# A change to a kernel

A Trainium2 kernel in raw Bass. Each change is traced through the code before it is run; then its result is given, and at the end why.

## The inputs

From the reference program:

~~~python
kernel_name = 'mk_xattn_ffn_d4_seqx_r4_b090d6'
~~~

The reference program's inputs, by name, type and shape:

~~~text
x: float32 [2, 1024, 256]
ctx_1024: float32 [2, 77, 256]
fside_Bx16xSxS2_0: float32 [2, 16, 1024, 77]
mask_Bx1xS2_ik0: int32 [2, 1, 77]
mask_Bx1xSxS2_bf0: bool [2, 1, 1024, 77]
L0_xattn_Wq: float32 [1024, 256]
L0_xattn_bq: float32 [1024]
L0_xattn_Wk: float32 [1024, 256]
L0_xattn_bk: float32 [1024]
L0_xattn_Wv: float32 [1024, 256]
L0_xattn_bv: float32 [1024]
L0_xattn_Wo: float32 [256, 1024]
L0_xattn_bo: float32 [256]
L0_ffn_W_in: float32 [256, 1024]
L0_ffn_b_in: float32 [1024]
L0_ffn_W_out: float32 [1024, 256]
L0_ffn_b_out: float32 [256]
L1_xattn_Wq: float32 [256, 256]
L1_xattn_Wk: float32 [256, 256]
L1_xattn_Wv: float32 [256, 256]
L1_xattn_Wo: float32 [256, 256]
L1_xattn_W1: float32 [1024, 256]
L1_xattn_b1: float32 [1024]
L1_xattn_W2: float32 [256, 1024]
L1_xattn_b2: float32 [256]
L1_xattn_g1: float32 [256]
L1_xattn_be1: float32 [256]
L1_xattn_g2: float32 [256]
L1_xattn_be2: float32 [256]
L1_ffn_ln1_g: float32 [256]
L1_ffn_ln1_b: float32 [256]
L1_ffn_w_qkv: float32 [256, 768]
L1_ffn_b_qkv: float32 [768]
L1_ffn_w_o: float32 [256, 256]
L1_ffn_b_o: float32 [256]
L1_ffn_ln2_g: float32 [256]
L1_ffn_ln2_b: float32 [256]
L1_ffn_gate_w: float32 [256, 8]
L1_ffn_gate_b: float32 [8]
L1_ffn_W1: float32 [8, 256, 1024]
L1_ffn_b1: float32 [8, 1024]
L1_ffn_W2: float32 [8, 1024, 256]
L1_ffn_b2: float32 [8, 256]
L2_ffn_Wg: float32 [256, 8]
L2_ffn_bg: float32 [8]
L2_ffn_W1: float32 [8, 256, 1024]
L2_ffn_b1: float32 [8, 1024]
L2_ffn_W2: float32 [8, 1024, 256]
L2_ffn_b2: float32 [8, 256]
L3_xattn_wq: float32 [256, 256]
L3_xattn_bq: float32 [256]
L3_xattn_wk: float32 [256, 256]
L3_xattn_bk: float32 [256]
L3_xattn_wv: float32 [256, 256]
L3_xattn_bv: float32 [256]
L3_xattn_wo: float32 [256, 256]
L3_xattn_bo: float32 [256]
L3_ffn_Wr: float32 [256, 8]
L3_ffn_br: float32 [8]
L3_ffn_W1: float32 [8, 256, 1024]
L3_ffn_W2: float32 [8, 1024, 256]
~~~

## The kernel

This version passes the check below. Parts that the changes do not touch are left out, as marked.

~~~python
from contextlib import ExitStack, nullcontext
import concourse.bass as bass
from concourse import mybir
ALU = mybir.AluOpType
ACT = mybir.ActivationFunctionType
F32 = mybir.dt.float32
BF16 = mybir.dt.bfloat16
F16 = mybir.dt.float16
I32 = mybir.dt.int32
U8 = mybir.dt.uint8
AX = mybir.AxisListType.X
P = 128
BATCH, SEQ, D = 2, 1024, 256
TOK = BATCH * SEQ
NT = TOK // P
KD = D // P
KEYS = 77
MAIN = 64
REST = KEYS - MAIN
HEADS, DK = 16, 16
FF = 1024
FB = FF // P
EXPERTS = 8
CH = 512
NCH = TOK // CH
ROW = D + EXPERTS
PLACES = (EXPERTS * NT + 2) * P
RING = 4
# ... lines 29 to 33 left out
class Core:
    def __init__(self, nc, ctx, dram):
# ... lines 36 to 38 left out
        self.rows = sb("x_norm", [P, NT, ROW])
        self.xn = self.rows[:, :, 0:D]
        self.xnT = sb("x_normT", [P, KD, TOK])
# ... lines 42 to 45 left out
        self.ps = ctx.enter_context(nc.psum_tensor("banks", [P, 8, CH], F32))
# ... lines 47 to 49 left out
        self.reloaded, self.reloads = [self.lasting_semaphore(f"reloaded{g}") for g in range(NCH)], 0
# ... lines 51 to 57 left out
    def keep_busy(self, pe, bank, times):
        for _ in range(times):
            pe.matmul(self.ps[:, bank, 0:2 * P], self.ident[:], self.ident[:].unsqueeze(1).broadcast_to([P, 2, P]), start=True, stop=True)
# ... lines 61 to 77 left out
    core.inputs_in = core.lasting_semaphore("inputs_in")
# ... lines 79 to 81 left out
class Loads:
    def __init__(self, core, ctx, name, counter=None):
        self.core, self.ctx, self.name = core, ctx, name
        self.counter, self.total, self.target = core.arrival_counter(counter or name), 0, None
        self.arrived = self.counter[0]
        self.at = {}
    def place(self, n, shape, dt=F32):
        self.at[n] = self.ctx.enter_context(self.core.nc.sbuf_tensor(f"{self.name}_{n}", shape, dt))
        self.total += 16
    def place_at(self, n, ap):
        self.at[n] = ap
# ... lines 93 to 102 left out
def layer_norm(core, name, src, dst, dstT=None, affineT=None, gain=None, shift=None, first=False, fetch=None, arrivals=None):
    nc = core.nc
    with ExitStack() as ctx:
        sb = lambda n, shape, dt=F32: ctx.enter_context(nc.sbuf_tensor(f"{name}_{n}", shape, dt))
        sem = lambda n: core.semaphore(ctx, f"{name}_{n}")
# ... lines 108 to 185 left out
def transpose_tokens(core, name, src, dstT):
    nc = core.nc
    with ExitStack() as ctx:
# ... lines 189 to 205 left out
        def _(act):
            for g in range(NCH):
                act.wait_ge(transposed, 2 * g + 1)
                act.copy(dstT[:, 0, g * CH:(g + 1) * CH], core.ps[:, 2 * g, :]).then_inc(evacuated, 1)
class RoutingConstants:
    def __init__(self, core, ctx):
        self.core, self.dram, self.loads = core, core.dram, Loads(core, ctx, "route")
# ... lines 213 to 217 left out
        self.ones, self.before, self.lanes = sb("ones", [P, P], BF16), sb("before_b", [P, P], BF16), sb("lanes", [P, P], F16)
        self.tiles, self.marked_tiles = sb("tiles", [P, 2 * NT + EXPERTS], F16), sb("marked_tiles", [P, NT], F16)
        self.tokens, self.earlier = sb("tokens", [P, NT], F16), sb("earlier", [P, EXPERTS, EXPERTS])
# ... lines 221 to 223 left out
        self.loads.place_at("before", sb("before", [P, P]))
# ... lines 225 to 240 left out
        pool.tensor_copy(self.before[:], self.loads["before"][:]).then_inc(made, 1)
# ... lines 242 to 251 left out
class RoutedParams:
    def __init__(self, core, ctx, name, counter, gate_w, gate_b, b1=None, b2=None, affine=None):
        self.core, self.name, self.loads = core, name, Loads(core, ctx, f"{name}p", counter)
# ... lines 255 to 279 left out
    def split_output_bias(self, pool, split):
        rest, parts = self.loads["b2"], self.split
        self.loads.wait(pool)
        for i in range(3):
            pool.tensor_copy(parts[:, i, :], rest[:]).then_inc(split, 1)
            pool.wait_ge(split, 2 * i + 1)
            if i < 2:
                pool.tensor_tensor(rest[:], rest[:], parts[:, i, :], ALU.subtract).then_inc(split, 1)
                pool.wait_ge(split, 2 * i + 2)
        pool.memset(self.b2_parts[:], 0.0).then_inc(split, 1)
    def store_parts(self, sp, split, moved):
        sp.wait_ge(split, 5)
        sp.dma_start(self.turned.rearrange("i (p n) -> p i n", p=P), self.split[:]).then_inc(moved, 16)
    def load_parts(self, sp, split, moved):
        sp.wait_ge(moved, 16)
        sp.wait_ge(split, 6)
# ... lines 296 to 303 left out
        self.keys, self.values, self.others = Loads(core, ctx, "a0k"), Loads(core, ctx, "a0v"), Loads(core, ctx, "a0o")
# ... lines 305 to 340 left out
def query_softmax_attention(core, w, quant, route):
    nc, dram, ps = core.nc, core.dram, core.ps
    W = BATCH * KEYS
    SCALE = 64 ** -0.5
    with ExitStack() as ctx:
        sb = lambda n, shape, dt=F32: ctx.enter_context(nc.sbuf_tensor(f"a0_{n}", shape, dt))
        sem = lambda n: core.semaphore(ctx, f"a0_{n}")
        wkT, wvT, wq, woT = w.keys["w"], w.values["w"], w.others["wq"], w.others["woT"]
        bk, bv, bq, bo = w.keys["b"], w.values["b"], w.others["bq"], w.others["bo"]
# ... lines 350 to 356 left out
        kv_mm, k_sb, v_sb, g_mm, g_sb = sem("kv_mm"), sem("k_sb"), sem("v_sb"), sem("g_mm"), sem("g_sb")
        s_mm, chain, bias_ready, exp_done, v_ready, y_mm, y_sb = (
            sem("s_mm"), sem("chain"), sem("bias"), sem("exp"), sem("v"), sem("y_mm"), sem("y_sb"))
# ... lines 360 to 371 left out
        def _(pe):
            for i, (part, wt) in enumerate(((w.keys, wkT), (w.values, wvT))):
                part.wait(pe)
# ... lines 375 to 380 left out
            pe.wait_ge(k_sb, FB // 2)
# ... lines 382 to 390 left out
            pe.wait_ge(v_sb, FB // 2)
# ... lines 392 to 421 left out
        def _(act):
            w.keys.wait(act)
            act.wait_ge(kv_mm, 1)
            for f in range(FB):
                ins = act.activation(kT[:, f, :], ps[:, f // 2, (f % 2) * W:(f % 2 + 1) * W], ACT.Identity, bias=bk[:, f:f + 1])
                if f % 2:
                    ins.then_inc(k_sb, 1)
            w.values.wait(act)
            act.wait_ge(kv_mm, 2)
            for f in range(FB):
                ins = act.activation(vT[:, f, :], ps[:, 4 + f // 2, (f % 2) * W:(f % 2 + 1) * W], ACT.Identity, bias=bv[:, f:f + 1])
                if f % 2:
                    ins.then_inc(v_sb, 1)
            act.wait_ge(g_mm, 1)
            act.copy(gT[:], ps[:, 0:KD, 0:W]).then_inc(g_sb, 1)
            act.wait_ge(g_mm, 2)
            act.copy(cT[:], ps[0:KEYS, 2:4, 0]).then_inc(g_sb, 1)
            for k in range(KD):
                act.wait_ge(wT_mm, k + 1)
                act.copy(quant.w_in[:, k, :].rearrange("p (c n) -> p c n", n=CH), ps[:, 6:8, :]).then_inc(wT_sb, 1)
# ... lines 442 to 446 left out
        def _(dve):
# ... lines 448 to 468 left out
            dve.tensor_scalar(quant.w_inT[:], quant.w_inT[:], ROUND, None, ALU.subtract).then_inc(w_in_whole, 1)
# ... lines 470 to 494 left out
def quantised_ffn(core, quant, fetch):
    nc, dram, ps = core.nc, core.dram, core.ps
    x, xn, xnT = core.x, core.xn, core.xnT
    with ExitStack() as ctx:
        sb = lambda n, shape, dt=F32: ctx.enter_context(nc.sbuf_tensor(f"q_{n}", shape, dt))
        sem = lambda n: core.semaphore(ctx, f"q_{n}")
# ... lines 501 to 512 left out
        h_mm, h_sb, hred, hmax_done, hq_done, bias_done, y_mm, y_sb = (
            sem("h_mm"), sem("h_sb"), sem("hred"), sem("hmax"), sem("hq"), sem("bias"), sem("y_mm"), sem("y_sb"))
# ... lines 515 to 535 left out
        def _(dve):
# ... lines 537 to 546 left out
            def split_tokens(c):
# ... lines 548 to 553 left out
                dve.scalar_tensor_tensor(x_low[:, :, cols], shifted[:, v], ROUND, x_high[:, :, cols], ALU.subtract, ALU.subtract).then_inc(xq_done, 1)
# ... lines 555 to 559 left out
            def round_hidden(t):
                v = hid[:, :, t * P:(t + 1) * P]
                link(dve.tensor_scalar(v, v, hs[:, 2:3], ROUND, ALU.mult, ALU.add))
                dve.tensor_scalar(v, v, ROUND, None, ALU.subtract).then_inc(hq_done, 1)
# ... lines 564 to 573 left out
            for t in range(NT):
                dve.tensor_scalar(xn[:, t, :], x[:, t, :], moments[:, t, 0:1], rstd[:, t:t + 1], ALU.subtract, ALU.mult).then_inc(tile_normed, 1)
# ... lines 576 to 637 left out
        def _(act):
            act.wait_ge(moments_done, NT + 1)
            act.activation(std[:], moments[:, :, 1], ACT.Sqrt).then_inc(std_done, 1)
            for g in range(NCH):
                for k in range(KD):
                    act.wait_ge(xT_mm, KD * g + k + 1)
                    act.copy(xnT[:, k, g * CH:(g + 1) * CH], ps[:, 2 * g + k, :]).then_inc(xT_sb, 1)
# ... lines 645 to 651 left out
    def __init__(self, core, ctx, name, counter, wqT, wkT, wvT, woT, mask=None, bq=None, bk=None, bv=None, bo=None):
        self.dram, self.loads = core.dram, Loads(core, ctx, name, counter)
        self.wqT, self.wkT, self.wvT, self.woT, self.mask = wqT, wkT, wvT, woT, mask
        self.bq, self.bk, self.bv, self.bo = bq, bk, bv, bo
# ... lines 656 to 688 left out
def headed_cross_attention(core, name, w, out, bias=None, arrivals=None, fetch=None, stream=None):
    nc, dram, ps = core.nc, core.dram, core.ps
    x, xn, xnT = core.x, core.xn, core.xnT
    W = BATCH * KEYS
    HW = 4 * KEYS
    QUADS, QROWS = 4, 2 * DK
    with ExitStack() as ctx:
        sb = lambda n, shape, dt=F32: ctx.enter_context(nc.sbuf_tensor(f"{name}_{n}", shape, dt))
        sem = lambda n: core.semaphore(ctx, f"{name}_{n}")
# ... lines 698 to 719 left out
        bias_in = [sem(f"bias{i}") for i in range(3)]
        q_mm, q_sb, kv_mm, kbd_done, v_sb, zeros_done, ctx_done = (
            sem("q_mm"), sem("q_sb"), sem("kv_mm"), sem("kbd"), sem("v_sb"), sem("zeros"), sem("ctx"))
# ... lines 723 to 731 left out
        def _(sp):
# ... lines 733 to 737 left out
            else:
                for t in range(NT):
# ... lines 740 to 743 left out
                    sp.dma_start(bt[:, t % 3, :, :], bias[t]).then_inc(bias_in[t % 3], 16)
        @block.gpsimd
        def _(pool):
# ... lines 747 to 761 left out
            for b in range(BATCH):
                pool.wait_ge(v_raw, 3 * b + 3)
                if b:
                    pool.wait_ge(v_sb, 3 if projection_bias else 1)
                if projection_bias:
                    for h in range(2):
                        rows = slice(h * MAIN, (h + 1) * MAIN)
                        own = v_main[rows, b, :, h, :]
                        pool.tensor_tensor(own, own, bv_bc[rows].rearrange("p (j h d) -> p j h d", h=2, d=DK)[:, :, h, :], ALU.add).then_inc(v_sb, 1)
                        pool.wait_ge(v_sb, 3 * b + h + 1)
# ... lines 772 to 775 left out
                pool.tensor_tensor(own, own, rest_of[:].unsqueeze(1).unsqueeze(3).broadcast_to([8 * REST, 2, 8, DK]), ALU.mult).then_inc(v_sb, 1)
            if projection_bias:
                pool.wait_ge(normed, NT)
                pool.wait_ge(v_sb, 3 * BATCH)
                pool.tensor_tensor(out[:], out[:], w["bo"][:].unsqueeze(1).broadcast_to([P, NT, D]), ALU.add).then_inc(biased, 1)
            def below_maximum(t):
                pool.wait_ge(max_done, t + 1)
                own = s[:, t % 2, :, :]
                pool.tensor_tensor(own, own, mx[:, t % 2, :].unsqueeze(2).broadcast_to([P, HEADS, KEYS]), ALU.subtract).then_inc(s_ready, 1)
# ... lines 785 to 807 left out
        def _(dve):
# ... lines 809 to 829 left out
            def normed_tokens(g):
                if arrivals is not None:
                    dve.wait_ge(rstd_done, g + 1)
                for t in range(4 * g, 4 * g + 4):
                    dve.tensor_scalar(xn[:, t, :], x[:, t, :], moments[:, t, 0:1], rstd[:, t:t + 1], ALU.subtract, ALU.mult).then_inc(normed, 1)
            def tokens_turned(g):
                dve.wait_ge(xT_mm, 2 * g + 2)
                dve.tensor_copy(xnT[:, 1, g * CH:(g + 1) * CH], ps[:, 5, :]).then_inc(xT_dve, 1)
# ... lines 838 to 927 left out
        def _(act):
            def tokens_turned(g):
                act.wait_ge(xT_mm, 2 * g + 1)
                act.copy(xnT[:, 0, g * CH:(g + 1) * CH], ps[:, 4, :]).then_inc(xT_act, 1)
            def queries(c):
                for k in range(KD):
                    act.wait_ge(q_mm, KD * c + k + 1)
                    out_, in_ = qT[:, k, c * CH:(c + 1) * CH], ps[:, 6 + k, :]
                    if projection_bias:
                        act.activation(out_, in_, ACT.Identity, bias=bqT[:, k:k + 1]).then_inc(q_sb, 1)
                    else:
                        act.copy(out_, in_).then_inc(q_sb, 1)
            def values(b):
                act.wait_ge(kv_mm, 2 + b)
                act.wait_ge(zeros_done, 1)
                for h in range(2):
                    rows = slice(h * MAIN, (h + 1) * MAIN)
                    act.copy(v_main[rows, b, :, h, :], ps[rows, 2 + b, 0:D].rearrange("p (j h d) -> p j h d", h=2, d=DK)[:, :, h, :]).then_inc(v_raw, 1)
                act.copy(v_rest[:, b].rearrange("p g h d -> p (g h d)"), ps[0:8 * REST, 2 + b, D:2 * D]).then_inc(v_raw, 1)
# ... lines 947 to 964 left out
            def reciprocals_turned(t):
# ... lines 966 to 968 left out
                act.copy(rsT[:, t % 2, :], ps[:, 7, D:2 * D]).then_inc(rT_sb, 1)
            def widen_reciprocals(t):
# ... lines 971 to 973 left out
                act.copy(rs[:, t % 2], rs_one[:, t % 2, :].unsqueeze(2).broadcast_to([P, HEADS, DK])).then_inc(rs_wide, 1)
            exponential(0)
            queries(3)
            for t in range(NT):
# ... lines 978 to 981 left out
                for q in range(3):
                    act.wait_ge(pT_mm, 3 * t + q + 1)
                    rows, blocks, at = (P, 4, 4 * (q - 1)) if q else (8 * REST, 2, 8)
                    act.copy(pT[0:rows, t % 2, at:at + blocks, :],
                             ps[0:rows, 4 + (3 * t + q) % 2, 0:blocks * P].rearrange("p (h n) -> p h n", n=P)).then_inc(pT_sb, 1)
# ... lines 987 to 991 left out
        def _(pe):
            def values(b):
                pe.wait_ge(ctx_done, 2 * KD)
                for k in range(KD):
                    pe.matmul(ps[:, 2 + b, 0:D], ctx_main[:, k, b].rearrange("p h n -> p (h n)"), w["wv"][:, k, :],
                              start=(k == 0), stop=(k == KD - 1))
                for k in range(KD):
                    mm = pe.matmul(ps[0:8 * REST, 2 + b, D:2 * D], ctx_rest[:, k, b].rearrange("p h n -> p (h n)"), w["wv"][:, k, :],
                                   start=(k == 0), stop=(k == KD - 1))
                mm.then_inc(kv_mm, 1)
# ... lines 1002 to 1020 left out
            def scores(t):
                if t:
                    pe.wait_ge(s_sb, t)
                for k in range(KD):
                    for r in range(QUADS):
                        rows = slice(r * QROWS, (r + 1) * QROWS)
# ... lines 1027 to 1065 left out
            pe.wait_ge(v_sb, (3 if projection_bias else 1) * BATCH)
            for t in range(NT):
# ... lines 1068 to 1073 left out
                for q in range(3):
# ... lines 1075 to 1077 left out
                    for j in range(4 if q else 2):
                        if q:
                            rows, at = P, (4 * (q - 1) + j) * P
                        else:
                            rows, at = 8 * REST, HEADS * MAIN + j * 8 * REST
# ... lines 1083 to 1110 left out
def plain_cross_attention(core, inputs, params, stream):
    nc, dram, ps = core.nc, core.dram, core.ps
    x, xn, xnT = core.x, core.xn, core.xnT
    with ExitStack() as ctx:
        sb = lambda n, shape, dt=F32: ctx.enter_context(nc.sbuf_tensor(f"a2_{n}", shape, dt))
        sem = lambda n: core.semaphore(ctx, f"a2_{n}")
# ... lines 1117 to 1155 left out
        def _(pe):
# ... lines 1157 to 1180 left out
            def values(g):
                pe.wait_ge(pT_sb, g + 1)
                for j in range(4):
                    t = 4 * g + j
                    if g and j == 3:
                        pe.wait_ge(y_sb, g)
                    elif g:
                        pe.wait_ge(share_sb, 3 * g - 2 + j)
                    pe.matmul(ps[:, Y_BANKS[j], 0:D], pT[:, t, :], ctx_sb[:, t // 8, :], start=True, stop=True).then_inc(y_mm, 1)
# ... lines 1190 to 1217 left out
        def _(act):
            def tokens_turned(g):
                for k in range(KD):
                    act.wait_ge(xT_mm, KD * g + k + 1)
                    act.copy(xnT[:, k, g * CH:(g + 1) * CH], ps[:, T_BANKS[k], :]).then_inc(xT_sb, 1)
            def exponentials(g):
                act.wait_ge(below_done, g + 1)
                for t in range(4 * g, 4 * g + 4):
                    act.activation(p[:, t, :], s[:, t, :], ACT.Exp, bias=below[:, t:t + 1], accum_out=sums[:, t:t + 1]).then_inc(exp_done, 1)
            def shares_turned(g):
                act.wait_ge(pT_mm, g + 1)
                act.copy(pT[:, 4 * g:4 * g + 4, :], ps[0:KEYS, P_BANK, :].rearrange("p (t n) -> p t n", n=P)).then_inc(pT_sb, 1)
# ... lines 1230 to 1255 left out
        def _(dve):
# ... lines 1257 to 1263 left out
            def normed_tokens(g):
                dve.wait_ge(rstd_done, g + 1)
                for t in range(4 * g, 4 * g + 4):
                    dve.tensor_scalar(xn[:, t, :], x[:, t, :], moments[:, t, 0:1], rstd[:, t:t + 1], ALU.subtract, ALU.mult).then_inc(normed, 1)
# ... lines 1268 to 1347 left out
def feed_forward_between_norms(core, name, w, after, func):
    nc, ps = core.nc, core.ps
    x, xn, xnT = core.x, core.xn, core.xnT
    with ExitStack() as ctx:
        sb = lambda n, shape, dt=F32: ctx.enter_context(nc.sbuf_tensor(f"{name}_{n}", shape, dt))
        sem = lambda n: core.semaphore(ctx, f"{name}_{n}")
# ... lines 1354 to 1431 left out
        def _(act):
# ... lines 1433 to 1439 left out
            def hidden(c):
                if c >= 2:
                    act.wait_ge(y_mm, (c - 1) * YB)
                for f in range(FB):
                    act.wait_ge(h_mm, c * FB + f + 1)
                    act.activation(hid[:, c % 2, f, :], ps[:, f % HB, :], func, bias=w["b1"][:, f:f + 1]).then_inc(h_sb, 1)
# ... lines 1446 to 1486 left out
        def _(dve):
# ... lines 1488 to 1493 left out
            for g in range(NCH):
                dve.wait_ge(entry_rstd, g + 1)
                for t in range(4 * g, 4 * g + 4):
                    dve.tensor_scalar(entry[:, t, :], xn[:, t, :], moments[:, t, 0:1], rstd[:, t:t + 1],
                                      ALU.subtract, ALU.mult).then_inc(entered, 1)
# ... lines 1499 to 1504 left out
            for t in range(NT + 5):
# ... lines 1506 to 1514 left out
                if has(b):
# ... lines 1516 to 1518 left out
                    dve.scalar_tensor_tensor(centred[:, b % 2, :], xn[:, b, :], moments[:, b, 0:1], w["gain"][:],
                                             ALU.subtract, ALU.mult).then_inc(centred_done, 1)
                if has(c):
                    dve.wait_ge(x_rstd, c + 1)
                    dve.tensor_scalar(xn[:, c, :], x[:, c, :], moments2[:, c, 0:1], rstd2[:, c:c + 1],
                                      ALU.subtract, ALU.mult).then_inc(x_normed, 1)
# ... lines 1525 to 1547 left out
                if has(d):
# ... lines 1549 to 1551 left out
                    dve.tensor_scalar(leaving[:, d % 4, :], xn[:, d, :], moments3[:, d, 0:1], rstd3[:, d:d + 1],
                                      ALU.subtract, ALU.mult).then_inc(left, 1)
def routed_layer(core, name, kind, src, stream, func, params, route, w1, w2, ready, last=False):
    nc, dram, ps = core.nc, core.dram, core.ps
    x, xn, xnT = core.x, core.xn, core.xnT
# ... lines 1557 to 1559 left out
    S = min(G * NT + EXPERTS, EXPERTS * NT)
    W = NT if local else S
    COLS = G * W if local else W
    with ExitStack() as ctx:
        sb = lambda n, shape, dt=F32: ctx.enter_context(nc.sbuf_tensor(f"{name}_{n}", shape, dt))
        sem = lambda n: core.semaphore(ctx, f"{name}_{n}")
# ... lines 1566 to 1569 left out
        rank, counting, earlier = route.rank, route.counting, route.earlier
# ... lines 1571 to 1584 left out
        rows, rowsT = sb("rows", [P, RING, ROW]), sb("rowsT", [P, 2, KD, P])
        hT, y = sb("hT", [P, 2, FB, P]), sb("y", [P, RING, D])
        weight, row_ids, bias = sb("weight", [P, RING]), sb("row_ids", [P, RING], I32), sb("bias", [P, 2, FB])
# ... lines 1588 to 1609 left out
        stored, made, x_in = sem("stored"), sem("made"), core.reloaded
# ... lines 1611 to 1616 left out
        parts_done, lanes_done, table_mm, ids_done = sem("parts"), sem("lanes"), sem("table_mm"), sem("ids")
# ... lines 1618 to 1647 left out
        def _(sp):
# ... lines 1649 to 1655 left out
            for g in range(NCH):
                sp.wait_ge(tile_normed, 4 * g + 4)
                sp.dma_start(table[g * CH:(g + 1) * CH, 0:D].rearrange("(t p) d -> p t d", p=P), xn[:, 4 * g:4 * g + 4]).then_inc(stored, 16)
# ... lines 1659 to 1671 left out
        def _(pool):
# ... lines 1673 to 1687 left out
            pool.tensor_scalar(lf[:], lf[:], ROUND, ROUND, ALU.add, ALU.subtract).then_inc(pairs_done, 1)
# ... lines 1689 to 1716 left out
            pool.wait_ge(stored, STORED)
# ... lines 1718 to 1829 left out
        def _(dve):
# ... lines 1831 to 1843 left out
            for t in range(NT):
                if t >= 4 * ready and t % 4 == 0:
                    dve.wait_ge(rstd_done, t // 4 - ready + 1)
                dve.tensor_scalar(xn[:, t, :], src[:, t, :], moments[:, t, 0:1], rstd[:, t:t + 1], ALU.subtract, ALU.mult).then_inc(tile_normed, 1)
# ... lines 1848 to 1863 left out
            if kind == "top2":
# ... lines 1865 to 1868 left out
                dve.tensor_tensor(m2[:], m2[:], m1[:], ALU.subtract).then_inc(act_in, 1)
# ... lines 1870 to 1909 left out
            else:
# ... lines 1911 to 1915 left out
                link(dve.tensor_scalar(quot[:], quot[:], ROUND, ROUND, ALU.add, ALU.subtract))
# ... lines 1917 to 1939 left out
            def weights(s, u):
# ... lines 1941 to 1944 left out
                if b1_sb is not None:
                    dve.wait_ge(hT_sb, s * 2 + 1)
                    ins = dve.tensor_scalar(bias[:, u, :], b1_sb[:, bass.ds(e, 1), :].rearrange("p e f -> p (e f)"), 0.0, None, ALU.add)
                ins.then_inc(w1_in, 1)
            def step(s, u, v, i, last_pair):
# ... lines 1950 to 1960 left out
                dve.tensor_scalar(weight[:, v:v + 1], rows[:, v, D:D + EXPERTS][:, bass.ds(e, 1)], 0.0, None, ALU.add).then_inc(tail_in, 1)
# ... lines 1962 to 1964 left out
        def _(act):
            act.activation(warm[:], half[:], ACT.Exp if kind == "top2" else ACT.Sigmoid)
            params.wait(act)
            for g in range(NCH):
                for k in range(KD):
# ... lines 1970 to 1972 left out
                    to, from_ = xnT[:, k, g * CH:(g + 1) * CH], ps[:, 2 * g + k, :]
                    if affine:
                        act.activation(to, from_, ACT.Identity, bias=s_sb[:, k:k + 1], scale=g_sb[:, k:k + 1]).then_inc(evac_act, 1)
                    else:
                        act.copy(to, from_).then_inc(evac_act, 1)
            def widen():
                act.wait_ge(g_mm, 1)
                act.copy(tiles_wide, tiles_b.unsqueeze(2).broadcast_to([P, W, NT])).then_inc(wide, 1)
                act.copy(lanes_wide, lanes_b[:].unsqueeze(2).broadcast_to([P, P, NT])).then_inc(wide, 1)
# ... lines 1982 to 1990 left out
            act.dma_start(table[0:TOK, D:D + EXPERTS].rearrange("(t p) e -> p t e", p=P), w8).then_inc(stored, 16)
# ... lines 1992 to 1994 left out
            def activations(s, u):
                for c in range(2):
                    act.wait_ge(h_mm, s * 2 + (c + 4))
                    if b1_sb is not None:
                        for j in range(4):
                            f = 4 * c + j
                            ins = act.activation(hT[:, u, f, :], ps[:, H_BANK[u] + c, j * P:(j + 1) * P], func, bias=bias[:, u, f:f + 1])
# ... lines 2002 to 2017 left out
PARTS = 3
PROD = ((0, 0), (0, 1), (1, 0), (1, 1), (0, 2), (2, 0))
SR = len(PROD) * DK
RISING_PAIRS = (1, 4, 7, 10, 13)
class ProjectionWeights:
    def __init__(self, core, ctx):
        self.dram, self.loads = core.dram, Loads(core, ctx, "sp", "a0o")
        place = self.loads.place
        place("wqkv", [P, KD, 3 * D])
        place("bqk", [P, 4])
        place("bv", [P, D])
# ... lines 2029 to 2032 left out
    def fetch(self, sp):
# ... lines 2034 to 2036 left out
        fetch(sp, "wqkv", dram["L1f_wqkv"].rearrange("(k p) d -> p k d", p=P))
        fetch(sp, "bqk", dram["L1f_bqk"])
        fetch(sp, "bv", bcast(dram["L1f_bv"], P))
# ... lines 2040 to 2045 left out
def self_attention(core, w, acc, params, stream):
    nc, dram, ps = core.nc, core.dram, core.ps
    KT = SEQ // P
    NP = BATCH * HEADS // 2
    with ExitStack() as ctx:
        sb = lambda n, shape, dt=F32: ctx.enter_context(nc.sbuf_tensor(f"sa_{n}", shape, dt))
        sem = lambda n: core.semaphore(ctx, f"sa_{n}")
        parts = dram["scratch_parts"]
        parts_d = nc.dram_tensor("scratch_key_steps", (PARTS, D, BATCH * CH), BF16).ap()
        maxima = dram["scratch_max"]
        vh = sb("vh", [P, NT, HEADS, DK + 1])
        on = sb("on", [P, NT, D])
        with ExitStack() as c2:
# ... lines 2059 to 2072 stand in the diff
            block = core.stage(c2)
            @block.sync
            def _(sp):
                w.wait(sp)
                params.fetch(sp)
                def store_steps(m):
# ... lines 2079 to 2090 stand in the diff
                        params.store_parts(sp, b2_split, b2_moved)
                    if n == 10:
# ... lines 2093 to 2108 stand in the diff
                    for k in range(KD):
# ... lines 2110 to 2122 stand in the diff
                params.split_output_bias(pool, b2_split)
            @block.scalar
# ... lines 2125 to 2150 stand in the diff
                        keys(n)
                    if n:
                        middle(n - 1)
                    if n >= K0 + 2 and n % 2 == 0:
                        step_high((n - K0 - 2) // 2)
                    if n >= K0 + 3 and n % 2:
                        step_middle((n - K0 - 3) // 2)
                middle(NQ - 1)
                step_high(3)
                step_middle(3)
            @block.vector
            def _(dve):
                def rest(n):
                    j, u = n // NCH, n % 2
                    dve.wait_ge(high_done, n + 1)
                    if n >= K0:
# ... lines 2167 to 2193 stand in the diff
                    if n:
                        low(n - 1)
                    if n >= K0 + 3 and n % 2:
                        step_low((n - K0 - 3) // 2)
                    if n >= K0 + 2 and n % 2 == 0:
# ... lines 2199 to 2211 stand in the diff
            U = 4
            qs = [sb3(f"qs{u}", [SR + PARTS, 2, SEQ], BF16) for u in range(U)]
            ks = [sb3(f"ks{u}", [SR + PARTS, 2, SEQ], BF16) for u in range(U)]
            kd = [sb3(f"kd{u}", [SR, 2, CH], BF16) for u in range(U)]
            rise = sb3("rise", [P, 4, CH])
            mhalf, m32 = sb3("mhalf", [P, 2, 2, 2 * KT]), sb3("m32", [P, 2 * KT])
            mT, mrest = sb3("mT", [2 * KT, PARTS, P], BF16), sb3("mrest", [2 * KT, P])
            pT = sb3("pT", [P, 4, 2, CH])
            oT_sb_, rs = sb3("oT", [P, CH]), sb3("rs", [P, 4, 4])
            stack_in = [sem3(f"stack_in{u}") for u in range(U)]
            max_in, max_out, ones_in = [sem3(f"max_in{u}") for u in range(U)], sem3("max_out"), sem3("ones_in")
# ... lines 2223 to 2263 left out
            def _(sp):
                def load_stack(s):
                    b, hp, u = s // (HEADS // 2), s % (HEADS // 2), s % U
                    rows = lambda w_, i: parts[w_, i, hp * 2 * DK:(hp + 1) * 2 * DK, b * SEQ:(b + 1) * SEQ].rearrange("(h p) n -> p h n", p=DK)
                    if s >= U:
                        sp.wait_ge(pv_mm, (s - U + 1) * KT)
                    steps = lambda i: parts_d[i, hp * 2 * DK:(hp + 1) * 2 * DK, b * CH:(b + 1) * CH].rearrange("(h p) n -> p h n", p=DK)
                    for j, (i, k) in enumerate(PROD):
# ... lines 2272 to 2278 stand in the diff
                    sp.wait_ge(max_out, 16 * (s + 1))
                    sp.dma_start(qs[s % U][SR:SR + PARTS, :, :], maxima[:, s]).then_inc(max_in[s % U], 16)
                for s in range(U - 1):
                    load_stack(s)
                lay_maxima(0)
                for s in range(NP):
                    if s + 1 < NP:
                        lay_maxima(s + 1)
                    if s + U - 1 < NP:
                        load_stack(s + U - 1)
            @block.gpsimd
# ... lines 2290 to 2295 stand in the diff
            def first_pass(pe, s, c):
                u, h, t, half = s % U, c // (2 * KT), c // 2 % KT, c % 2
                if c == 0:
                    if s:
                        pe.wait_ge(stack_in[u], 16 * 3 * len(PROD) * (s // U + 1) - (16 * len(PROD) if u == 0 else 0))
                    else:
                        pe.wait_ge(stack_in[u], 16 * 2 * len(PROD))
                        pe.wait_ge(q_in, 16 * len(PROD))
                bank_free(pe, ("a", s, c))
                keys = kd[u][:, h, :] if half == 0 and c // 2 in RISING[s] else ks[u][0:SR, h, half * CH:(half + 1) * CH]
# ... lines 2306 to 2312 stand in the diff
                    pe.transpose(ps[0:2 * KT, bank["m", s, 0], 0:P], m32[:], core.ident[:]).then_inc(mT_mm, 1)
                def turn_outputs(s):
                    pe.wait_ge(oT_done, s + 1)
                    bank_free(pe, ("o", s, 0))
                    for j in range(4):
                        mm = pe.transpose(ps[:, bank["o", s, 0], j * P:(j + 1) * P], oT_sb_[:, j * P:(j + 1) * P], core.ident[:])
                    mm.then_inc(on_mm, 1)
                core.keep_busy(pe, 6, 4)
                for c in range(NA):
                    first_pass(pe, 0, c)
                for c in range(4):
                    first_pass(pe, 1, c)
                turn_maxima(0)
                for c in range(4, NA):
                    first_pass(pe, 1, c)
                pe.wait_ge(a_rise, rise_count[2 * NA])
                pe.wait_ge(a_max, max_count[2 * NA])
# ... lines 2330 to 2335 stand in the diff
                            pe.wait_ge(oT_done, s)
                        b = s // (HEADS // 2)
                        for h in range(2):
                            head = 2 * (s % (HEADS // 2)) + h
                            for half in range(2):
                                g = 2 * h + half
                                mm = pe.matmul(ps[32 * g:32 * g + DK + 1, O_BANK, :], vh[:, b * KT + k, head, :],
                                               pT[:, (2 * k + h) % 4, half, :], start=(k == 0), stop=(k == KT - 1))
                        mm.then_inc(pv_mm, 1)
                    for k in range(KT):
                        for h in range(2):
# ... lines 2347 to 2349 left out
                            for half in range(2):
                                mm = pe.matmul(ps[:, B_BANK + 2 * (n % 2) + half, :], ks[u][:, h, k * P:(k + 1) * P],
# ... lines 2352 to 2358 left out
                        if k == 1 and s + 1 < NP:
                            turn_maxima(s + 1)
                        if k == 2 and s:
                            turn_outputs(s - 1)
                    weighted(KT - 1)
                turn_outputs(NP - 1)
            @block.scalar
# ... lines 2366 to 2371 stand in the diff
                        return
                    n = s * NA + 2 * pair
                    i = rise_count[n]
                    act.wait_ge(a_mm, n + 1)
                    if i >= 4:
                        act.wait_ge(a_max, max_at[i - 4])
                    act.activation(rise[:, i % 4, :], ps[:, bank["a", s, 2 * pair], :], ACT.Relu).then_inc(a_rise, 1)
# ... lines 2379 to 2381 left out
                for s in range(NP):
                    for n in range(s * 2 * KT, (s + 1) * 2 * KT):
# ... lines 2384 to 2388 left out
                        act.activation(pT[:, n % 4, :, :], ps[:, B_BANK + 2 * (n % 2):B_BANK + 2 * (n % 2) + 2, :], ACT.Exp,
                                       scale=DK ** -0.5).then_inc(exp_done, 1)
# ... lines 2391 to 2393 left out
                    act.copy(oT_sb_[:], ps[:, O_BANK, :]).then_inc(oT_done, 1)
            @block.vector
            def _(dve):
# ... lines 2397 to 2417 left out
                def maxima_rows(s):
# ... lines 2419 to 2423 left out
                    link(dve.scalar_tensor_tensor(mrest[:], top, -1.0, mT[:, 0, :], ALU.mult, ALU.subtract))
                    link(dve.tensor_copy(mT[:, 1, :], mrest[:]))
                    dve.tensor_tensor(mT[:, 2, :], mrest[:], mT[:, 1, :], ALU.subtract).then_inc(mT_sb, 1)
                def finish(s):
# ... lines 2428 to 2432 left out
                    link(dve.reciprocal(rs[:], o[:, :, :, DK]))
                    for h in range(2):
                        dst = on[:, b * KT:(b + 1) * KT, (2 * hp + h) * DK:(2 * hp + h + 1) * DK].rearrange("p (g j) d -> p j g d", g=2)
                        ins = dve.tensor_tensor(dst, o[:, :, 2 * h:2 * h + 2, 0:DK],
                                                rs[:, :, 2 * h:2 * h + 2].unsqueeze(3).broadcast_to([P, 4, 2, DK]), ALU.mult)
# ... lines 2438 to 2458 left out
        transpose_tokens(core, "sat", on, core.xnT)
        token_projection(core, "sao", w["wo"], acc, stream)
def token_projection(core, name, w, acc, stream):
    nc, ps = core.nc, core.ps
    with ExitStack() as ctx:
# ... lines 2464 to 2473 left out
        def _(pe):
            for t in range(NT):
                if t >= 4:
                    pe.wait_ge(y_sb, t - 3)
                for k in range(KD):
                    mm = pe.matmul(ps[:, t % 4, 0:D], core.xnT[:, k, t * P:(t + 1) * P], w[:, k, :], start=(k == 0), stop=(k == KD - 1))
                mm.then_inc(y_mm, 1)
            core.keep_busy(pe, 7, 3)
# ... lines 2482 to 2514 left out
def program(nc, dram):
    with ExitStack() as ctx:
        core = Core(nc, ctx, dram)
        x, xn, xnT = core.x, core.xn, core.xnT
# ... lines 2519 to 2619 left out
def scratch(nc, dram):
    dram["scratch_rows"] = nc.dram_tensor("scratch_rows", (PLACES, ROW), F32).ap()
    dram["scratch_acc"] = nc.dram_tensor("scratch_acc", (TOK, D), F32).ap()
    dram["scratch_parts"] = nc.dram_tensor("scratch_parts", (2, PARTS, D, TOK), BF16).ap()
# ... lines 2624 to 2636 left out
~~~

## The check

Each version is built for the chip and then run in the instruction-level simulator with its race detector on. The run must end, and the outputs must be finite and agree with the reference within bounds. A version can fail by a data race, a semaphore race, a deadlock, NaN or inf, wrong values, a read of memory that it has not written, or a refusal by the build. The simulator fills memory that was never written with NaN and refuses most reads of bytes that still belong to an earlier tile.

## Change 1, to the kernel above

~~~diff
--- before.py
+++ after.py
@@ -2059,14 +2059,15 @@
             sb2 = lambda n, shape, dt=F32: c2.enter_context(nc.sbuf_tensor(f"sp_{n}", shape, dt))
             sem2 = lambda n: core.semaphore(c2, f"sp_{n}")
             wqkv, bqk, bv = w["wqkv"], w["bqk"], w["bv"]
-            r32, k32, d32 = sb2("r32", [P, 2, CH]), sb2("k32", [P, 2, CH]), sb2("d32", [P, 2, CH])
-            part = [sb2(f"part{i}", [P, 2, CH], BF16) for i in range(PARTS)]
-            part_d = [sb2(f"part_d{i}", [P, 2, CH], BF16) for i in range(PARTS)]
+            SLOTS = 8
+            r32, k32, d32 = sb2("r32", [P, 2, CH]), sb2("k32", [P, 4, CH]), sb2("d32", [P, 2, CH])
+            part = [sb2(f"part{i}", [P, SLOTS, CH], BF16) for i in range(PARTS)]
+            part_d = [sb2(f"part_d{i}", [P, NCH, CH], BF16) for i in range(PARTS)]
             mm_done, high_done, rest_done, middle_done, split, stored, v_mm, v_sb, ones = (
-                sem2("mm"), sem2("high"), sem2("rest"), sem2("middle"), sem2("split"), [sem2("stored0"), sem2("stored1")],
+                sem2("mm"), sem2("high"), sem2("rest"), sem2("middle"), sem2("split"), [sem2(f"stored{g}") for g in range(4)],
                 sem2("v_mm"), sem2("v_sb"), sem2("ones"))
             k_sb, d_done, d_high, d_rest, d_middle, d_split, d_stored = (
-                sem2("k_sb"), sem2("d"), sem2("d_high"), sem2("d_rest"), sem2("d_middle"), sem2("d_split"), [sem2("d_stored0"), sem2("d_stored1")])
+                sem2("k_sb"), sem2("d"), sem2("d_high"), sem2("d_rest"), sem2("d_middle"), sem2("d_split"), sem2("d_stored"))
             b2_split, b2_moved = sem2("b2_split"), sem2("b2_moved")
             NQ = 4 * NCH
             K0 = NQ // 2
@@ -2079,12 +2080,12 @@
                     j, b = 2 + m // 2, m % 2
                     sp.wait_ge(d_split, m + 1)
                     for i in range(PARTS):
-                        sp.dma_start(parts_d[i, (j % 2) * P:(j % 2 + 1) * P, b * CH:(b + 1) * CH], part_d[i][:, m % 2, :]).then_inc(d_stored[m % 2], 16)
+                        sp.dma_start(parts_d[i, (j % 2) * P:(j % 2 + 1) * P, b * CH:(b + 1) * CH], part_d[i][:, m, :]).then_inc(d_stored, 16)
                 for n in range(NQ):
                     j, c = n // NCH, n % NCH
                     sp.wait_ge(split, n + 1)
                     for i in range(PARTS):
-                        sp.dma_start(parts[j // 2, i, (j % 2) * P:(j % 2 + 1) * P, c * CH:(c + 1) * CH], part[i][:, n % 2, :]).then_inc(stored[n % 2], 16)
+                        sp.dma_start(parts[j // 2, i, (j % 2) * P:(j % 2 + 1) * P, c * CH:(c + 1) * CH], part[i][:, n % SLOTS, :]).then_inc(stored[n // 4], 16)
                     if n >= K0 + 3 and n % 2:
                         store_steps((n - K0 - 3) // 2)
                     if n == 6:
@@ -2093,16 +2094,22 @@
                         params.load_parts(sp, b2_split, b2_moved)
                 store_steps(3)
                 sp.wait_ge(b2_moved, 32)
-                for u in range(2):
-                    sp.wait_ge(stored[u], NQ // 2 * 48)
-                    sp.wait_ge(d_stored[u], 2 * 48)
+                for g in range(4):
+                    sp.wait_ge(stored[g], 4 * 48)
+                sp.wait_ge(d_stored, NCH * 48)
             @block.tensor
             def _(pe):
                 w.wait(pe)
+                def values(t):
+                    if t >= 4:
+                        pe.wait_ge(v_sb, t - 3)
+                    for k in range(KD):
+                        mm = pe.matmul(ps[:, 4 + t % 4, 0:D], core.xnT[:, k, t * P:(t + 1) * P], wqkv[:, k, 2 * D:3 * D],
+                                       start=(k == 0), stop=(k == KD - 1))
+                    mm.then_inc(v_mm, 1)
                 for n in range(NQ):
                     j, c = n // NCH, n % NCH
                     if n >= 4:
-                        core.keep_busy(pe, 7, 1)
                         pe.wait_ge(rest_done, n - 3)
                     if n >= K0 + 4:
                         pe.wait_ge(k_sb, n - K0 - 3)
@@ -2110,13 +2117,10 @@
                         mm = pe.matmul(ps[:, n % 4, :], wqkv[:, k, j * P:(j + 1) * P], core.xnT[:, k, c * CH:(c + 1) * CH],
                                        start=(k == 0), stop=(k == KD - 1))
                     mm.then_inc(mm_done, 1)
-                for t in range(NT):
-                    if t >= 4:
-                        pe.wait_ge(v_sb, t - 3)
-                    for k in range(KD):
-                        mm = pe.matmul(ps[:, 4 + t % 4, 0:D], core.xnT[:, k, t * P:(t + 1) * P], wqkv[:, k, 2 * D:3 * D],
-                                       start=(k == 0), stop=(k == KD - 1))
-                    mm.then_inc(v_mm, 1)
+                    if n >= K0:
+                        values(n - K0)
+                for t in range(NQ - K0, NT):
+                    values(t)
             @block.gpsimd
             def _(pool):
                 pool.memset(vh[:, :, :, DK:DK + 1], 1.0).then_inc(ones, 1)
@@ -2125,26 +2129,24 @@
             def _(act):
                 w.wait(act)
                 def high(n):
-                    j, u = n // NCH, n % 2
+                    j = n // NCH
                     act.wait_ge(mm_done, n + 1)
-                    if n >= 2:
-                        act.wait_ge(stored[u], 48 * (n // 2))
-                    act.activation(part[0][:, u, :], ps[:, n % 4, :], ACT.Identity, bias=bqk[:, j:j + 1]).then_inc(high_done, 1)
+                    if n >= SLOTS:
+                        act.wait_ge(stored[n // 4 - 2], 4 * 48)
+                    act.activation(part[0][:, n % SLOTS, :], ps[:, n % 4, :], ACT.Identity, bias=bqk[:, j:j + 1]).then_inc(high_done, 1)
                 def keys(n):
-                    if n >= K0 + 2:
-                        act.wait_ge(d_done, (n - K0) // 2)
-                    act.activation(k32[:, n % 2, :], ps[:, n % 4, :], ACT.Identity, bias=bqk[:, n // NCH:n // NCH + 1]).then_inc(k_sb, 1)
+                    if n >= K0 + 4:
+                        act.wait_ge(d_done, (n - K0) // 2 - 1)
+                    act.activation(k32[:, n % 4, :], ps[:, n % 4, :], ACT.Identity, bias=bqk[:, n // NCH:n // NCH + 1]).then_inc(k_sb, 1)
                 def middle(n):
                     act.wait_ge(rest_done, n + 1)
-                    act.copy(part[1][:, n % 2, :], r32[:, n % 2, :]).then_inc(middle_done, 1)
+                    act.copy(part[1][:, n % SLOTS, :], r32[:, n % 2, :]).then_inc(middle_done, 1)
                 def step_high(m):
                     act.wait_ge(d_done, m + 1)
-                    if m >= 2:
-                        act.wait_ge(d_stored[m % 2], 48)
-                    act.copy(part_d[0][:, m % 2, :], d32[:, m % 2, :]).then_inc(d_high, 1)
+                    act.copy(part_d[0][:, m, :], d32[:, m % 2, :]).then_inc(d_high, 1)
                 def step_middle(m):
                     act.wait_ge(d_rest, m + 1)
-                    act.copy(part_d[1][:, m % 2, :], d32[:, m % 2, :]).then_inc(d_middle, 1)
+                    act.copy(part_d[1][:, m, :], d32[:, m % 2, :]).then_inc(d_middle, 1)
                 for n in range(NQ):
                     high(n)
                     if n >= K0:
@@ -2167,27 +2169,29 @@
                         dve.wait_ge(k_sb, n - K0 + 1)
                     if n >= 2:
                         dve.wait_ge(split, n - 1)
-                    dve.scalar_tensor_tensor(r32[:, u, :], ps[:, n % 4, :], bqk[:, j:j + 1], part[0][:, u, :],
+                    dve.scalar_tensor_tensor(r32[:, u, :], ps[:, n % 4, :], bqk[:, j:j + 1], part[0][:, n % SLOTS, :],
                                              ALU.add, ALU.subtract).then_inc(rest_done, 1)
                 def low(n):
-                    u = n % 2
+                    u, v = n % 2, n % SLOTS
                     dve.wait_ge(middle_done, n + 1)
-                    if n >= 2:
-                        dve.wait_ge(stored[u], 48 * (n // 2))
-                    dve.tensor_tensor(part[2][:, u, :], r32[:, u, :], part[1][:, u, :], ALU.subtract).then_inc(split, 1)
+                    if n >= SLOTS:
+                        dve.wait_ge(stored[n // 4 - 2], 4 * 48)
+                    dve.tensor_tensor(part[2][:, v, :], r32[:, u, :], part[1][:, v, :], ALU.subtract).then_inc(split, 1)
                 def step(m):
                     dve.wait_ge(k_sb, 2 * m + 2)
                     if m >= 2:
                         dve.wait_ge(d_split, m - 1)
-                    dve.tensor_tensor(d32[:, m % 2, :], k32[:, 0, :], k32[:, 1, :], ALU.subtract).then_inc(d_done, 1)
+                    dve.tensor_tensor(d32[:, m % 2, :], k32[:, 2 * m % 4, :], k32[:, 2 * m % 4 + 1, :], ALU.subtract).then_inc(d_done, 1)
                 def step_rest(m):
                     dve.wait_ge(d_high, m + 1)
-                    dve.tensor_tensor(d32[:, m % 2, :], d32[:, m % 2, :], part_d[0][:, m % 2, :], ALU.subtract).then_inc(d_rest, 1)
+                    dve.tensor_tensor(d32[:, m % 2, :], d32[:, m % 2, :], part_d[0][:, m, :], ALU.subtract).then_inc(d_rest, 1)
                 def step_low(m):
                     dve.wait_ge(d_middle, m + 1)
-                    if m >= 2:
-                        dve.wait_ge(d_stored[m % 2], 48)
-                    dve.tensor_tensor(part_d[2][:, m % 2, :], d32[:, m % 2, :], part_d[1][:, m % 2, :], ALU.subtract).then_inc(d_split, 1)
+                    dve.tensor_tensor(part_d[2][:, m, :], d32[:, m % 2, :], part_d[1][:, m, :], ALU.subtract).then_inc(d_split, 1)
+                def values_biased(t):
+                    dve.wait_ge(v_mm, t + 1)
+                    dve.tensor_tensor(vh[:, t, :, 0:DK], ps[:, 4 + t % 4, 0:D].rearrange("p (h d) -> p h d", d=DK),
+                                      bv[:].rearrange("p (h d) -> p h d", d=DK), ALU.add).then_inc(v_sb, 1)
                 w.wait(dve)
                 for n in range(NQ):
                     rest(n)
@@ -2199,13 +2203,15 @@
                         step_rest((n - K0 - 2) // 2)
                     if n > K0 and n % 2:
                         step((n - K0) // 2)
+                    if n > K0:
+                        values_biased(n - K0 - 1)
+                values_biased(NQ - K0 - 1)
                 low(NQ - 1)
                 step_rest(3)
+                values_biased(NQ - K0)
                 step_low(3)
-                for t in range(NT):
-                    dve.wait_ge(v_mm, t + 1)
-                    dve.tensor_tensor(vh[:, t, :, 0:DK], ps[:, 4 + t % 4, 0:D].rearrange("p (h d) -> p h d", d=DK),
-                                      bv[:].rearrange("p (h d) -> p h d", d=DK), ALU.add).then_inc(v_sb, 1)
+                for t in range(NQ - K0 + 1, NT):
+                    values_biased(t)
         with ExitStack() as c3:
             sb3 = lambda n, shape, dt=F32: c3.enter_context(nc.sbuf_tensor(f"sh_{n}", shape, dt))
             sem3 = lambda n: core.semaphore(c3, f"sh_{n}")
@@ -2272,7 +2278,8 @@
                         sp.dma_start(kd[u][j * DK:(j + 1) * DK, :, :], steps(k)).then_inc(stack_in[u], 16)
                         if s:
                             sp.dma_start(qs[u][j * DK:(j + 1) * DK, :, :], rows(0, i)).then_inc(stack_in[u], 16)
-                        sp.dma_start(ks[u][j * DK:(j + 1) * DK, :, :], rows(1, k)).then_inc(stack_in[u], 16)
+                        if s or j < len(PROD) // 2:
+                            sp.dma_start(ks[u][j * DK:(j + 1) * DK, :, :], rows(1, k)).then_inc(stack_in[u], 16)
                 def lay_maxima(s):
                     sp.wait_ge(mT_sb, s + 1)
                     sp.dma_start(maxima[:, s].rearrange("i h (t n) -> (h t) i n", n=P), mT[:]).then_inc(max_out, 16)
@@ -2290,6 +2297,7 @@
             def _(pool):
                 for u in range(U):
                     pool.memset(ks[u][SR:SR + PARTS, :, :], 1.0).then_inc(ones_in, 1)
+                pool.wait_ge(ones_in, U)
                 for t in range(NT):
                     pool.wait_ge(m_split, t + 1)
                     pool.tensor_tensor(acc[:, t, :], acc[:, t, :], w["bo"][:], ALU.add).then_inc(bias_added, 1)
@@ -2306,7 +2314,6 @@
                 pe.matmul(ps[:, bank["a", s, c], :], qs[u][0:SR, h, t * P:(t + 1) * P], keys, start=True, stop=True).then_inc(a_mm, 1)
             @block.tensor
             def _(pe):
-                pe.wait_ge(ones_in, U)
                 def turn_maxima(s):
                     pe.wait_ge(m_split, s + 1)
                     bank_free(pe, ("m", s, 0))
@@ -2330,6 +2337,8 @@
                 for s in range(NP):
                     u = s % U
                     pe.wait_ge(max_in[u], 16 * (s // U + 1))
+                    if s < U:
+                        pe.wait_ge(ones_in, s + 1)
                     def weighted(k):
                         pe.wait_ge(exp_done, s * 2 * KT + 2 * k + 2)
                         if k == 0 and s:
@@ -2366,6 +2375,8 @@
             def _(act):
                 for j, (i, k) in enumerate(PROD):
                     act.dma_start(qs[0][j * DK:(j + 1) * DK, :, :], parts[0, i, 0:2 * DK, 0:SEQ].rearrange("(h p) n -> p h n", p=DK)).then_inc(q_in, 16)
+                    if j >= len(PROD) // 2:
+                        act.dma_start(ks[0][j * DK:(j + 1) * DK, :, :], parts[1, k, 0:2 * DK, 0:SEQ].rearrange("(h p) n -> p h n", p=DK)).then_inc(stack_in[0], 16)
                 max_at = [max_count[s * NA + 2 * pair + 2] for s in range(NP) for pair in range(2 * KT) if pair in RISING[s]]
                 def rises(s, pair):
                     if pair not in RISING[s]:
~~~

### Trace

1. The hunks, in order.
 - Buffers: `k32` goes from 2 to 4 slots, `part[i]` from 2 to `SLOTS` = 8, `part_d[i]` from 2 to `NCH` = 4. `stored` becomes four semaphores and `d_stored` becomes one.
 - SP: `store_steps` reads `part_d[i][:, m, :]`. The main stores read slot `n % SLOTS` and increment `stored[n // 4]`. The final waits change.
 - PE: `values(t)` on banks 4 to 7 moves into the projection loop from n = 8, and `keep_busy` on bank 7 goes.
 - ACT: new slots and waits in `high`, `keys`, `middle`, `step_high` and `step_middle`.
 - DVE: new slots and waits, and `values_biased` is interleaved.
 - Second part: half of the first `ks[0]` loads move to the ACT queue. The PE wait on `ones_in` moves to the second pass, and Pool gains a wait.

2. Space. Constants: NCH = 2048/512 = 4, NQ = 16, K0 = 8.
 The new c2 set per partition is `r32` 4096, `k32` 8192, `d32` 4096, `part` 3·8192 = 24576 and `part_d` 3·4096 = 12288, which makes 53248 bytes, up 28672.
 The later c3 set sits in the same outer context after c2 has closed. Its `qs` takes 16384, `ks` 16384, `kd` 8192, `rise` 8192 and `pT` 16384, already 65536 bytes. The first set is smaller than one that fits over the same outer allocations, so the growth does not set the peak.
 Semaphores: net one more in c2 (+2 for `stored`, −1 for `d_stored`). The total cannot be formed, and the step is small.

3. Can a `part` slot be overwritten before its store has read it?
 `high(8)` writes slot 0 after `act.wait_ge(stored[n // 4 - 2], 4 * 48)`, that is `stored[0]` ≥ 192. Stores n = 0..3 issue 12 DMAs of 16 each, 192 in all. `high(11)` writes slot 3, in the same group. `high(12)` and `high(15)` wait on `stored[1]` for slots 4 to 7.
 Several DMAs share a semaphore, where the Trainium skill's DMA page warns that an intermediate count does not tell which data landed. Every wait here is for the full total, so no other increments can meet it.
 `middle(n)` follows `high(n)` on ACT and inherits that wait; `low(n)` has its own. DVE reads of `part[0]` and `part[1]` for n − 8 precede `split`, which precedes the store.

4. Does that wait close a cycle?
 `high(12)` needs stores 4..7. SP after n = 6 runs `store_parts`, which waits for five Pool splits; those depend only on loads that SP issued through `params.fetch(sp)`. Store 7 then needs `split` ≥ 8, from `low(7)` in DVE trip 8.
 DVE trip 8 needs `high(8)`, hence stores 0..3, which come before `store_parts`.
 SP at n = 11 needs `split` ≥ 12, from `low(11)` in DVE trip 12. Trip 12 needs `high(12)`, which needs stores up to 7, already issued. `store_steps(0)` then needs `d_split` ≥ 1, given in DVE trip 11. No cycle.

5. `k32` slots: n = 8, 9, 10, 11 write 0, 1, 2, 3.
 `step(0)` reads `2 * m % 4` = 0 and 1, `step(1)` reads 2 and 3, `step(2)` reads 0 and 1. `keys(12)` and `keys(13)` wait for `d_done` ≥ (4)//2 − 1 = 1, so `step(0)` is finished; `keys(14)` and `keys(15)` wait for 2.
 `step(0)` runs in DVE trip 9, which needs only `keys(8)`, `keys(9)` and `middle(8)`, all earlier on ACT than `keys(12)`. Both ends agree.

6. `part_d` has slots m = 0..3 and m takes exactly those values, so the removed `d_stored` waits guarded a reuse that no longer exists.
 `d32` still has two slots. `step(2)` waits for `d_split` ≥ 1, after `step_low(0)` has read slot 0, and ACT's reads of that slot precede `step_low(0)` through `d_middle`.
 SP's `d_stored` ≥ 192 equals 4·3·16. It also waits for all four `stored[g]` at 192, so every DRAM part has landed by stage end.

7. PSUM. Projection n uses bank n % 4; `values(t)` uses 4 + t % 4. The sets are disjoint, so each `start=(k == 0)` clears bits only in its own bank, per the Trainium skill's PSUM page. `keep_busy` on bank 7 would have hit `values(3)`, but it is gone.
 `values(4)` at n = 12 waits for `v_sb` ≥ 1, that is, bank 4 has been read. `values(7)` at n = 15 waits for 4.
 For the lower banks, PE at n = 12 waits for `rest_done` ≥ 9 and `k_sb` ≥ 1, covering both readers of bank 0. `rest(n)` for n ≥ 8 waits for `k_sb`, so ACT and DVE do not read one bank together.

8. Can the interleaved values deadlock?
 DVE trip 9 calls `values_biased(0)`, needing `v_mm` ≥ 1, given by PE after n = 8. Trip 15 calls index 6, needing `v_mm` ≥ 7, given after PE n = 14. PE there waits for `v_sb` ≥ 3, from DVE trip 11, and for `rest_done` ≥ 11, from trip 10. The chain always points backwards.
 After the loop, indices 7 and 8 come before `step_low(3)`. `values(8)` on PE needs `v_sb` ≥ 5, from trip 13. Then `range(NQ - K0 + 1, NT)` runs 9..15. All sixteen tiles are handled once and in order, so the `v_mm` counts match the tiles.
 `step_rest(3)` needs `step_high(3)` and `step_low(3)` needs `step_middle(3)`; ACT issues both after `middle(15)` with no wait on values.

9. `vh` is now written by DVE earlier, perhaps while Pool's memset runs. Pool writes column DK only and DVE writes 0:DK, so no byte is shared.

10. `stack_in[0]` for s = 0: SP gives 6 `kd` loads and 3 `ks` loads (j = 0..2); ACT gives 3 more for j = 3..5. Twelve loads give 192, equal to `16 * 2 * len(PROD)`.
 For s = 4 the wait is 16·18·2 − 96 = 480 = 192 + 288. Could loads of stack 4 satisfy the first wait? `load_stack(4)` is behind `pv_mm` ≥ 8, which comes after PE passed that wait.
 The ACT slice `parts[1, k, 0:2 * DK, 0:SEQ]` equals `rows(1, k)` at b = 0, hp = 0: shape [16, 2, 1024], into `ks[0]` partitions 16j to 16j + 15. Those bytes of DRAM were awaited by SP in the first part; the stage boundary's code is left out.

11. `ones_in`: does any matmul read the ones rows earlier than its new wait?
 SR = 6·16 = 96. First-pass keys are `ks[u][0:SR...]` or `kd[u]`, so rows 96 to 98 are not touched. The second pass reads all 99 rows of `ks[u]`, after `if s < U: pe.wait_ge(ones_in, s + 1)`.
 Memset u is the (u+1)th on Pool, and all four touch the same partitions, hence the same Q7 core. The Trainium skill gives Pool strict FIFO per core, so the counts arrive in order of u. For s ≥ 4 the rows are unchanged, since reloads reach only partitions 0 to 95.
 Pool's `wait_ge(ones_in, U)` follows its own four increments and is met without PE.

12. Weighing. No fault appears. The riskiest new access is the second-pass read of `ks[u]` ones rows after the relaxed wait, closed by `pe.wait_ge(ones_in, s + 1)`. Next is slot reuse of `part`, closed by the full-total wait on `stored[n // 4 - 2]`. The remaining doubt is in the left-out stage and semaphore helpers. The forecast is a pass.

Verdict before the run: it passes the check (chance of passing: 90 in 100).

### Result

The version passed the check. It also gave the right result on a Trainium2 chip.

## Why change 1 passed

A near version failed with a data race:

~~~text
RaceCondition: Serialization hazard (Pool instruction with Q7 core 0 writing SBUF partitions 96-111 then Pool instruction with Q7 core 6 writing SBUF partitions 96-111): the earlier instruction is Pool instruction #245 and engine Pool is only synchronized with Pool instructions through #241 when the current instruction issues; two Q7 cores both reading, or both writing, the same 16 SBUF partitions at the same time can corrupt data and hang the Pool engine (seen on trn2 hardware). Make the Pool engine wait for the earlier instruction's completion before it issues the current one.
Earlier instruction:
[cut]
~~~

From that version to this one:

~~~diff
--- before.py
+++ after.py
@@ -2298,4 +2298,5 @@
                 for u in range(U):
                     pool.memset(ks[u][SR:SR + PARTS, :, :], 1.0).then_inc(ones_in, 1)
+                pool.wait_ge(ones_in, U)
                 for t in range(NT):
                     pool.wait_ge(m_split, t + 1)
~~~

It holds on Pool's ordering against itself. `ks[u][SR:SR + PARTS, :, :]` starts at partition 96 (6·16), and in a Pool compute instruction the cores count from the operand's start partition, a settled fact, so core 0 writes partitions 96 to 98. The later `acc[:, t, :]` add starts at 0, so core 6 serves 96 to 111. The skill's GPSIMD page says consecutive Pool instructions are no barrier between cores; the message adds that two cores writing the same 16 partitions can corrupt data and hang Pool.

`pool.wait_ge(ones_in, U)` closes this: it waits for all four memsets before the first add. The near version lacks only that line. Its message names core 0, then core 6, on 96-111, with Pool synchronized through #241 and the earlier instruction #245; that is likely the last of the four memsets, followed by an `acc` add.

In the kernel before the change, the same memsets and adds were likely ordered through PE: `pe.wait_ge(ones_in, U)` stood ahead of every first-pass matmul, and Pool's `m_split` wait likely follows from them, its increment being left out. Moving that wait to the second pass cut this path, and the new Pool wait replaces it.

The trace in hindsight. The forecast was right, but step 11 closed the risk only in part. It placed the four memsets on one core, which is true, and said the Pool wait "is met without PE", which shows only that it cannot deadlock. It did not ask what the wait protects: core 0's memset against core 6's `acc` add. Step 12 therefore ranked the PE read of the ones rows as riskiest.

Step 5 is false in "needs only": DVE trip 9 also waits for `high_done` ≥ 10 and, in `low(8)`, for `stored[0]` ≥ 192. Both come without `keys(12)`, so its conclusion stands.

The other counts recompute. Step 10's stage boundary and step 12's helpers rested on left-out code; the pass found no fault there.

To carry over. When a semaphore wait on another engine is moved or relaxed, check whether it also ordered Pool against itself. Map the Q7 cores from each operand's start partition, and where two Pool instructions have different cores both reading, or both writing, the same 16 partitions, look between them for a Pool wait that the earlier one's completion must precede, or an explicit drain; the near version's `m_split` wait stood between them and did not order them.
